# A change to a kernel

A Trainium2 kernel in Tile. Each change is traced through the code before it is run; then its result is given, and at the end why.

## The kernel

This version passes the check below. Parts that the changes do not touch are left out, as marked.

~~~python
from contextlib import ExitStack
from itertools import cycle
import concourse.bass as bass
import concourse.tile as tile
from concourse import mybir
from concourse.masks import make_identity
from concourse._compat import with_exitstack
F32 = mybir.dt.float32
AF = mybir.ActivationFunctionType
ALU = mybir.AluOpType
BF16 = mybir.dt.bfloat16
F16 = mybir.dt.float16
I32 = mybir.dt.int32
AX = mybir.AxisListType
P = 128
CW = 512
GW = 32
NQ = P // GW
HALF = P // 2
ROW = 520
LEAD = 3, 4
EH = 8
SEG = 4
WAKE = 14
LISTED = 2
LN_EPS = 1e-5
SUM_EPS = 1e-5
SLOPE = 0.01
LEAST_SCORE = -8872.0
LEAST_LOGIT = -88.0
LATE = 10, 11, 16
OWN = 1, 6, 7, 8, 12, 13, 14, 15, 17, 18
def list_rooms(n_blocks):
    rooms = [0, 8, 7, 6, 5, 5] + 6 * [4]
    return (rooms + n_blocks * [3])[:n_blocks]
@with_exitstack
def kernel_body(
# ... lines 38 to 44 left out
    b2: bass.AP,
    W_sa: bass.AP,
    a_sa: bass.AP,
    W_gcnb: bass.AP,
# ... lines 49 to 53 left out
):
    nc = tc.nc
    NP, D = x.shape
    HID = W1.shape[1]
    NB = NP // P
    KD = D // P
    chunks = [(c0, min(CW, NP - c0)) for c0 in range(0, NP, CW)]
    back = [(c0, CW) for c0 in range(NP - CW, NP % CW - 1, -CW)]
    if NP % CW:
        back.append((0, NP % CW))
    listed_chunks = back[:LISTED]
    ND = listed_chunks[-1][0]
    dense_chunks = [(c0, min(CW, ND - c0)) for c0 in range(0, ND, CW)]
    made_order = []
    for k, c in enumerate(dense_chunks):
        for c0, w in (c, *listed_chunks[k : k + 1]):
            made_order += range(c0 // P, (c0 + w) // P)
    place = {i: n for n, i in enumerate(made_order)}
    NG = NP // GW
    rooms = list_rooms(NB)
    extra = [int(i in OWN) for i in range(NB)]
    first = [2 * sum(rooms[:i]) for i in range(NB)]
    NL = 2 * sum(rooms)
    keep = ctx.enter_context(tc.tile_pool(name="keep", bufs=1))
    dram = ctx.enter_context(tc.tile_pool(name="dram", bufs=1, space=bass.MemoryType.DRAM))
    psA = ctx.enter_context(tc.tile_pool(name="psA", bufs=4, space=bass.MemoryType.PSUM))
    psB = ctx.enter_context(tc.tile_pool(name="psB", bufs=4, space=bass.MemoryType.PSUM))
    def bank(pool, name):
        return pool.tile([P, CW], F32, tag="bank", name=name)
    def kept(shape, name, dtype=F32):
        return keep.tile(shape, dtype, tag=name, name=name)
    ident = kept([P, P], "ident")
    make_identity(nc, ident)
    ones = kept([P, 1], "ones")
    nc.vector.memset(ones, 1.0)
    eps = kept([P, 1], "eps")
    nc.vector.memset(eps, LN_EPS)
    root = kept([P, 1], "root")
    nc.scalar.activation(root, eps, AF.Sqrt)
    awake = bank(psB, "awake")
    for _ in range(WAKE):
        nc.tensor.matmul(awake[:, :P], ident, ident, start=True, stop=True)
    W_sa_sb = kept([P, KD, D], "W_sa_sb")
    bab_row = kept([P, 2], "bab_row")
    w_own = kept([P, 2, D], "w_own")
    node = [kept([P, 3], f"node{i}") for i in range(NB)]
    s_left = {}
    s_hub = kept([P, P], "s_hub")
    x1_dram = [dram.tile([P, D], F32, tag=f"x1_{i}", name=f"x1_{i}") for i in range(NB)]
    h_dram = dram.tile([NP, ROW], F32, tag="h_rows", name="h_rows")
    g_dram = dram.tile([NP, HID], F32, tag="g_rows", name="g_rows")
    w_dram = dram.tile([2, D], F32, tag="w_scores", name="w_scores")
    row_h = kept([P, NL], "row_h", I32)
    row_a = kept([P, NL], "row_a", I32)
    overflow = kept([P, 1], "overflow", I32)
    ae = [
        kept([P, 2 * (r + extra[i]), 2 * GW], f"ae{i}") if r else None for i, r in enumerate(rooms)
    ]
    def segments(i):
        r = rooms[i] + extra[i]
        n = -(-r // SEG)
        cuts = [-(-r * k // n) for k in range(n + 1)]
        return list(zip(cuts, cuts[1:]))
    hubp = ctx.enter_context(tc.tile_pool(name="hubp", bufs=6))
    a_hub = hubp.tile([P, NB, P], F32, tag="a_hub", name="a_hub", bufs=1)
    es_hub = hubp.tile([P, P], F32, tag="es", name="es_hub", bufs=1)
    NR = 12
    GR = 24
    AE_PER = 2
    rows = [
        hubp.tile([P, 2, ROW], F32, tag=f"rows{k}", name=f"rows{k}", bufs=1) for k in range(NR // 2)
    ]
    hrow = [t[:, k, :] for t in rows for k in range(2)]
    def made_row(i):
        return hrow[place[i] % NR]
    for t in rows:
        nc.vector.memset(t[:, :, D:], 0.0)
    def gather(dst, table, rows, last):
        return nc.gpsimd.indirect_dma_start(
            out=dst, out_offset=None, in_=table,
            in_offset=bass.IndirectOffsetOnAxis(ap=rows, axis=0),
            bounds_check=last, oob_is_err=False,
        )
    adj_groups = adjT.rearrange("j (b i) -> (j b) i", i=GW)
    listed, fetched = set(), [0] * NB
    def gather_adj():
        order = []
        for n, (c0, w) in enumerate(back):
            order += range(c0 // P, (c0 + w) // P)[:: 1 if n < LISTED else -1]
        for i in order:
            if not i:
                continue
            r = rooms[i]
            for k0, k1 in segments(i):
                for q in range(2):
                    for k in range(max(k0, extra[i]), k1):
                        while (i, q) not in listed:
                            yield None
                        f = first[i] + q * r + k - extra[i]
                        fetched[i] += 1
                        yield gather(
                            ae[i][:, 2 * k0 + q * (k1 - k0) + k - k0, :GW], adj_groups,
                            row_a[:, f : f + 1], NP * NG - 1,
                        )
    def load_own(i):
        n = segments(i)[0][1]
        for h in range(2):
            rows = slice(i * P + h * HALF, i * P + (h + 1) * HALF)
            nc.scalar.dma_start(
                ae[i][h * HALF : (h + 1) * HALF, 0 : n + 1 : n, :GW],
                adjT[rows, rows].rearrange("j (q i) -> j q i", i=GW),
            )
    columns = gather_adj()
    def pace(g, matmul):
        tc.add_manual_dep(
            g.ins, matmul.ins.name,
            mybir.DependencyInfo(mybir.DependencyClass.Sync, mybir.DependencyReason.DATA),
            reason="pace",
        )
    def gather_behind(matmul):
        g = next(columns, None)
        if g is not None:
            pace(g, matmul)
    def queued(*insts):
        behind = ExitStack()
        for inst in insts:
            if inst is not None:
                behind.enter_context(tc.issue_after(inst.ins))
        return behind
    def ln_relu(dst, src, pool, name, stats_behind=(), root_behind=(), relu_behind=()):
        stats = pool.tile([P, 6], F32, tag="bn6", name=f"bn_{name}", bufs=3)
        with queued(*stats_behind):
            nc.vector.bn_stats(stats, src)
        ln = pool.tile([P, 5], F32, tag="ln5", name=f"ln_{name}", bufs=3)
        nc.vector.bn_aggr(ln[:, 0:2], stats)
        with queued(*root_behind):
            nc.scalar.activation(ln[:, 2:3], ln[:, 1:2], AF.Sqrt, bias=eps)
        nc.vector.reciprocal(ln[:, 3:4], ln[:, 2:3])
        scaled = nc.vector.scalar_tensor_tensor(
            ln[:, 4:5], ln[:, 0:1], -1.0, ln[:, 3:4], op0=ALU.mult, op1=ALU.mult
        )
        with queued(*relu_behind):
            made = nc.scalar.activation(dst, src, AF.Relu, bias=ln[:, 4:5], scale=ln[:, 3:4])
        return scaled, made
    def masked_exp(e, adj):
        nc.vector.scalar_tensor_tensor(e, e, SLOPE, e, op0=ALU.mult, op1=ALU.max)
        done = nc.scalar.activation(e, e, AF.Exp, scale=-1.0)
        nc.vector.scalar_tensor_tensor(e, adj, 0.0, e, op0=ALU.not_equal, op1=ALU.mult)
        return done
    def scores(e, s_l, s_r):
        nc.vector.tensor_scalar(e, s_l, s_r, LEAST_SCORE, op0=ALU.add, op1=ALU.max)
    with (
        tc.tile_pool(name="l0", bufs=1) as l0,
        tc.tile_pool(name="l0w", bufs=2) as l0w,
        tc.tile_pool(name="adjp", bufs=4) as adjp,
    ):
        def load_adj(j, c, name, n=1):
            c0, w = c
            t = adjp.tile([P, 2 * CW], F32, tag="adj", name=f"{name}_{c0}_{j}")
            t = t[:, : n * w].rearrange("p (k i) -> p k i", i=w)
            rows = adjT[j * P : (j + n) * P, c0 : c0 + w]
            nc.sync.dma_start(t, rows.rearrange("(k p) i -> p k i", p=P))
            return t
        NU = D // HID
        u = [hrow[i // NU][:, i % NU * HID : (i % NU + 1) * HID] for i in range(NB)]
        free = -(-NB // NU)
        W1_sb = hrow[free][:, :D].rearrange("p (k f) -> p k f", f=HID)
        hTs = [t[:, :D].rearrange("p (k n) -> p k n", n=P) for t in hrow[free + 1 : free + 3]]
        b1_col = l0.tile([HID, 1], F32, tag="b1_col", name="b1_col")
        b2_row = l0.tile([P, D], F32, tag="b2_row", name="b2_row")
        W2_sb = l0.tile([HID, D], F32, tag="W2_sb", name="W2_sb")
        w_rows = l0.tile([P, 2, D], F32, tag="w_rows", name="w_rows")
        nc.scalar.dma_start(b1_col, b1)
        HUB_LOADS = 5
        def load_hub(k):
            rows = slice(k * NB // HUB_LOADS * P, (k + 1) * NB // HUB_LOADS * P)
            nc.scalar.dma_start(
                a_hub[:, k * NB // HUB_LOADS : (k + 1) * NB // HUB_LOADS, :],
                adjT[rows, :P].rearrange("(j p) i -> p j i", p=P),
            )
        def load_weights():
            nc.scalar.dma_start(W2_sb, W2)
            nc.scalar.dma_start(b2_row, b2.partition_broadcast(P))
            nc.scalar.dma_start(W_sa_sb, W_sa.rearrange("(k p) f -> p k f", p=P))
            nc.scalar.dma_start(w_own, w_self.partition_broadcast(P))
            nc.scalar.dma_start(bab_row, b_ab.partition_broadcast(P))
        g = {}
        xs, hs = {}, {}
        x_loaded, scaled, h_turned, u_made = {}, {}, {}, {}
        def load_x(i):
            xs[i] = l0w.tile([P, D], F32, tag="x", name=f"x_{i}", bufs=5)
            x_loaded[i] = nc.sync.dma_start(xs[i], x[i * P : (i + 1) * P, :])
        def normalize(i):
            hs[i] = l0w.tile([P, D], F32, tag="h", name=f"h_{i}", bufs=GR // NU)
            with tc.high_priority():
                scaled[i], _ = ln_relu(
                    hs[i], xs.pop(i), l0w, f"a{i}", [scaled.get(i - 2)],
                    [h_turned.get(i - 3), u_made.get(i - 4)],
                    [h_turned.get(i - 2), u_made.get(i - 3)],
                )
        def turn_h(i):
            h = hs.pop(i)
            pt = bank(psB, f"pt_{i}")
            for k in range(KD):
                nc.tensor.transpose(pt[:, k * P : (k + 1) * P], h[:, k * P : (k + 1) * P], ident)
            hs[i] = hTs[i % 2]
            h_turned[i] = nc.scalar.copy(hs[i].rearrange("p k n -> p (k n)"), pt)
        def make_u(i):
            hT = hs.pop(i)
            pu = bank(psB, f"pu_{i}")
            for k in range(KD):
                nc.tensor.matmul(
                    pu[:, :HID], hT[:, k, :], W1_sb[:, k, :], start=(k == 0), stop=(k == KD - 1)
                )
            u_made[i] = nc.scalar.copy(u[i], pu[:, :HID])
        def make_g(c, acc):
            c0, w = c
            n = w // P
            gT = l0w.tile([HID, CW], F32, tag="gT", name=f"gT_{c0}", bufs=3)
            relu = nc.scalar.activation(gT[:, :w], acc[:, :w], AF.Relu, bias=b1_col)
            pg = bank(psB, f"pg_{c0}")
            for b in range(w // P):
                nc.tensor.transpose(pg[:, b * P : (b + 1) * P], gT[:, b * P : (b + 1) * P], ident)
            gs = l0.tile([P, n, HID], F32, tag=f"g{c0}", name=f"g{c0}")
# ... lines 278 to 283 left out
        def kept0(shape, name, dtype):
            return l0.tile(shape, dtype, tag=name, name=name)
        MG = CW // GW
        NT = NB + 1
        begin = kept0([P, MG, NB], "begin", BF16)
        apart = kept0([P, NQ], "apart", BF16)
        before = kept0([P, P], "before", BF16)
# ... lines 291 to 299 left out
        def make_constants():
# ... lines 301 to 310 left out
            for t, op, base in ((before, ALU.is_gt, 0), (shift, ALU.is_equal, -1)):
# ... lines 312 to 315 left out
                )
            yield
            nc.vector.memset(lower, 1.0)
            nc.gpsimd.affine_select(
                lower, lower, pattern=[[0, 1]], compare_op=ALU.is_ge, fill=0.0, base=-HALF,
                channel_multiplier=1,
            )
# ... lines 323 to 326 left out
            tc.add_manual_dep(
# ... lines 328 to 332 left out
            nc.gpsimd.memset(limit[:, :NQ], float(2 * NP))
            for r in sorted(set(rooms[1:])):
                i0, n = rooms.index(r), rooms.count(r)
                cols = slice(first[i0], first[i0] + n * 2 * r)
# ... lines 337 to 344 left out
                )
            yield
            for t, by in ((place_col, -float(HALF)), (group_col, 2.0)):
                nc.vector.scalar_tensor_tensor(
                    t, lower.to_broadcast([P, NL]), by, t, op0=ALU.mult, op1=ALU.add
                )
            yield
            for t in ae[1:]:
                nc.gpsimd.memset(t[:, :, :GW], 0.0)
            behind.close()
        def make_lists(nth, most):
            c0, w = back[nth]
            g0, n = c0 // GW, w // GW
            def small(shape, name, dtype, bufs=2):
                return l0w.tile(shape, dtype, tag=name, name=f"{name}_{c0}", bufs=bufs)
            flag = small([P, MG, NB], "flag", BF16)
            nc.vector.tensor_scalar(flag[:, :n, :], most[:, :n, :], 0.0, None, op0=ALU.is_gt)
            for b in range(w // P):
                if extra[c0 // P + b]:
                    groups = slice(b * NQ, (b + 1) * NQ)
                    own = flag[:, groups, c0 // P + b]
                    nc.vector.tensor_tensor(own, own, apart, ALU.mult)
            upto = small([P, MG, NB], "upto", BF16)
            flat = "p b j -> p (b j)"
            nc.vector.tensor_tensor_scan(
                upto[:, :n, :].rearrange(flat), begin[:, :n, :].rearrange(flat),
                flag[:, :n, :].rearrange(flat), 0.0, op0=ALU.mult, op1=ALU.add,
            )
            count = small([P, MG], "count", BF16)
# ... lines 374 to 378 left out
            )
            yield
            p_off = bank(psB, f"p_off_{c0}")
            nc.tensor.matmul(p_off[:, :n], before, count[:, :n], start=True, stop=True)
            nc.tensor.matmul(p_off[:, MG : MG + n], every, count[:, :n], start=True, stop=True)
            offset = small([P, MG], "offset", F32)
            nc.vector.tensor_copy(offset[:, :n], p_off[:, :n])
            nc.vector.tensor_tensor(
                size[:, g0 : g0 + n], p_off[:, MG : MG + n], limit[:, g0 : g0 + n], ALU.is_gt
            )
            step = steps[nth % 2]
            p_sh = bank(psB, f"p_sh_{c0}")
            nc.tensor.matmul(
# ... lines 392 to 396 left out
            )
            yield
            batches = []
            for i in range(c0 // P, (c0 + w) // P):
                for q in range(2 if rooms[i] else 0):
                    if not batches or sum(rooms[k] for k, _ in batches[-1]) + rooms[i] > CW // NT:
                        batches.append([])
                    batches[-1].append((i, q))
            for batch in batches:
                col = {}
# ... lines 407 to 410 left out
                f0 = first[batch[0][0]] + batch[0][1] * rooms[batch[0][0]]
                at = l0w.tile([P, CW // NT, 2, HALF], BF16, tag="at", name=f"at_{f0}")
                for i, q in batch:
                    r, k = rooms[i], col[i, q]
                    for h in range(2):
                        b = NQ * i + 2 * h + q - g0
                        nc.vector.tensor_scalar(
                            at[:, k : k + r, h, :],
                            place_row[:, : r * HALF].rearrange("p (k m) -> p k m", m=HALF),
                            offset[:, b : b + 1], None, op0=ALU.is_ge,
                        )
                    yield
                yield
                pl = bank(psB, f"p_list_{f0}")
                plv = pl[:, : m * NT].rearrange("p (c j) -> p c j", j=NT)
                for i, q in batch:
                    for k in range(col[i, q], col[i, q] + rooms[i]):
                        for h in range(2):
                            nc.tensor.matmul(
                                plv[h * HALF : (h + 1) * HALF, k, :], at[:, k, h, :],
                                step[:, NQ * i + 2 * h + q - g0, :], start=True, stop=True,
                            )
                yield
                past = l0w.tile([P, CW // NT, NB], BF16, tag="past", name=f"past_{f0}", bufs=1)
                nc.vector.tensor_tensor(
# ... lines 436 to 438 left out
                jb = l0w.tile([P, CW // NT], F32, tag="jb", name=f"jb_{f0}")
                nc.vector.tensor_reduce(jb[:, :m], past[:, :m, :], axis=AX.X, op=ALU.add)
                nc.vector.scalar_tensor_tensor(
                    jb[:, :m], jb[:, :m], float(P), plv[:, :, NB], op0=ALU.mult, op1=ALU.add
                )
                nc.vector.tensor_scalar(
                    row_h[:, f0 : f0 + m], jb[:, :m], float(NP - 1), None, op0=ALU.min
                )
                nc.vector.scalar_tensor_tensor(
                    row_a[:, f0 : f0 + m], jb[:, :m], float(NG), group_col[:, f0 : f0 + m],
                    op0=ALU.mult, op1=ALU.add,
                )
                listed.update(batch)
                yield
        for i in range(4):
            load_x(i)
            if i == 1:
                nc.sync.dma_start(W1_sb, W1.rearrange("(k p) f -> p k f", p=P))
        for i in range(3):
            normalize(i)
# ... lines 459 to 462 left out
        for n, c in enumerate(back):
# ... lines 464 to 466 left out
            most = l0w.tile([P, MG, NB], F32, tag="most", name=f"most_{c0}")
            for j in range(NB):
# ... lines 469 to 477 left out
                if j % per == 0:
                    with queued(x_loaded[min(j + 4, NB - 1)] if n == 0 else None):
                        tile_a = load_adj(j, c, "a1", min(per, NB - j))
                a = tile_a[:, j % per, :]
                added = nc.tensor.matmul(
                    acc[:, :w], u[j], a[:, :w], start=(j == 0), stop=(j == NB - 1)
                )
                both = 2 if n else 1
                if j % both == 0:
                    tiles = tile_a[:, j % per : j % per + both, :]
                    with queued(scaled[min(j + 3, NB - 1)] if n == 0 else None):
                        nc.vector.tensor_reduce(
                            most[:, : w // GW, j : j + both],
# ... lines 491 to 493 left out
                if j >= 2:
                    next(lists, None)
                if j % 4 if w == CW else j % 2:
                    gather_behind(added)
                if n == 0 and j % 2 == 0:
                    with queued(scaled[min(j + 3, NB - 1)]):
                        next(constants, None)
            for work in (lists, constants):
                for _ in work:
                    pass
            chunk_end = make_g(c, acc)
            with tc.issue_after(chunk_end.ins):
# ... lines 506 to 509 left out
                for i in OWN:
                    if n and c0 <= i * P < c0 + w:
                        load_own(i)
            lists = make_lists(n, most)
            next(lists)
        for s in range(2):
            a_row = l0w.tile([P, D], F32, tag="h", name=f"a_row_{s}", bufs=GR // NU)
            nc.scalar.dma_start(a_row, a_sa[s * D : (s + 1) * D].partition_broadcast(P))
            col = l0w.tile([P, KD], F32, tag="w_col", name=f"w_col_{s}")
            pw = bank(psB, f"pw_{s}")
            for k in range(KD):
                junk = l0w.tile([P, D], BF16, tag="junk", name=f"junk_w_{s}_{k}", bufs=1)
                nc.vector.scalar_tensor_tensor(
                    junk, W_sa_sb[:, k, :], 1.0, a_row, op0=ALU.mult, op1=ALU.mult,
                    accum_out=col[:, k : k + 1],
                )
                nc.tensor.transpose(
                    pw[:, k * P : (k + 1) * P], col[:, k : k + 1].to_broadcast([P, P]), ident
                )
            nc.vector.tensor_copy(w_rows[:, s, :], pw)
# ... lines 530 to 532 left out
        def score(i, h, s, into):
            junk = l0w.tile([P, D], BF16, tag="junk", name=f"junk_{i}_{s}", bufs=1)
            return nc.vector.scalar_tensor_tensor(
                junk, h, 1.0, w_rows[:, s, :], op0=ALU.mult, op1=ALU.mult, accum_out=into
            )
        def own_logits(i, h, junk):
            for s in range(2):
                nc.vector.scalar_tensor_tensor(
                    junk, h[:, :D], 1.0, w_own[:, s, :], op0=ALU.mult, op1=ALU.mult,
                    accum_out=node[i][:, 1 + s : 2 + s],
                )
            nc.vector.tensor_tensor(node[i][:, 1:3], node[i][:, 1:3], bab_row, ALU.add)
        def store_row(i):
            nc.sync.dma_start(h_dram[i * P : (i + 1) * P, :], made_row(i))
        def make_h1(c, sT, last):
            c0, w = c
            blocks = list(range(c0 // P, (c0 + w) // P))
            fetch = iter(blocks)
            def load_next():
                for i in fetch:
                    xs[i] = l0w.tile([P, D], F32, tag="x", name=f"xb_{i}", bufs=5)
                    nc.sync.dma_start(xs[i], x[i * P : (i + 1) * P, :])
                    with queued(last_row[1] if last else None):
                        nc.vector.tensor_tensor(xs[i], xs[i], b2_row, ALU.add)
                    break
            load_next()
            load_next()
            yield
            for b, i in enumerate(blocks):
                load_next()
                x1 = xs.pop(i)
                while place[i] - NR >= len(e_added):
                    next(hubs)
                with tc.high_priority():
                    px = bank(psB, f"px_{i}")
                    last_row[2] = nc.tensor.matmul(
                        px, sT[:, b * P : (b + 1) * P], W2_sb, start=True, stop=True
                    )
                    nc.vector.tensor_tensor(x1, px, x1, ALU.add)
                    nc.scalar.dma_start(x1_dram[i], x1)
                    h = made_row(i)
                    _, last_row[0] = ln_relu(h[:, :D], x1, l0w, f"b{i}")
                    score(i, h[:, :D], 1, h[:, D : D + 1])
                if c0:
                    rows_made.add(i)
                yield
                last_row[1] = score(i, made_row(i)[:, :D], 0, node[i][:, 0:1])
                unstored.append(i)
                if last or len(unstored) > 3:
                    store_row(unstored.pop(0))
                if not extra[i] and i not in LATE:
                    own_logits(
                        i, made_row(i),
                        l0w.tile([P, D], BF16, tag="junk", name=f"junk_{i}", bufs=1),
                    )
                if b == 1 and unturned:
                    unturned.pop()()
                yield
            unturned.append(lambda: turn_logits(c0, w))
            if last:
                unturned.pop()()
            yield
        def turn_logits(c0, w):
            n = w // P
            blocks = range(c0 // P, (c0 + w) // P)
            pl = bank(psB, f"pl_{c0}")
            for b, i in enumerate(blocks):
                nc.tensor.transpose(
                    pl[:, b * P : (b + 1) * P], node[i][:, 0:1].to_broadcast([P, P]), ident
                )
            left = kept([P, n, 2 * GW], f"s_left{c0}")
            plv = pl[:, :w].rearrange("p (b i) -> p b i", i=P)
            nc.scalar.copy(left[:HALF], plv[:HALF, :, :HALF])
            nc.scalar.copy(left[HALF:], plv[HALF:, :, HALF:])
            if c0 == 0:
                nc.scalar.copy(s_hub, pl[:, :P])
            for b, i in enumerate(blocks):
                s_left[i] = left[:, b, :]
            rows_made.update(blocks)
        rows_made, unstored, unturned = set(), [], []
        last_row = [None, None, None]
        def add_hubs():
            def add(k, i, s, n):
                nc.tensor.matmul(
                    acc_hub[k], s, made_row(i)[:, :D], start=(n == 0), stop=(n == NB - 1)
                )
            for n, i in enumerate(made_order):
                while i not in rows_made:
                    yield
                add(0, i, a_hub[:, i, :], n)
                if i not in e_hub:
                    make_e_hub()
                yield
                if n:
                    before_i = made_order[n - 1]
                    add(1, before_i, e_hub[before_i], n - 1)
                    e_added.add(before_i)
                    yield
            add(1, made_order[-1], e_hub[made_order[-1]], NB - 1)
        e_hub, e_added, last_e = {}, set(), [None, None]
        def make_e_hub():
            n = len(e_hub)
            if n == NB:
                return
            i = made_order[n]
            if i not in rows_made or n - len(e_added) >= EH:
                return
            e = e_hub[i] = hubp.tile([P, P], F32, tag="e_hub", name=f"e_hub_{i}", bufs=EH)
            scores(e, s_hub, made_row(i)[:, D : D + 1])
            last_e[0] = masked_exp(e, a_hub[:, i, :])
            if n == 0:
                last_e[1] = nc.vector.tensor_copy(es_hub, e)
            else:
                last_e[1] = nc.vector.tensor_tensor(es_hub, es_hub, e, ALU.add)
        def slots():
            for c0, w in listed_chunks:
                for i in range(c0 // P, (c0 + w) // P):
                    for k in range(rooms[i]):
                        for q in range(2):
                            yield first[i] + q * rooms[i] + k
        g_slots, g_rows, g_taken, g_tile = slots(), {}, [], [None]
        def gather_g(n):
            for f in g_slots:
                k = len(g_taken) % NU
                if not k:
                    g_tile[0] = l0w.tile([P, D], F32, tag="h", name=f"g_row_{f}", bufs=GR // NU)
                t = g_tile[0][:, k * HID : (k + 1) * HID]
                g_taken.append(f)
                gather(t, g_dram[:, :], row_h[:, f : f + 1], NP - 1)
                g_rows[f] = t
                n -= 1
                if not n:
                    break
        def list_sums():
            for c0, w in listed_chunks:
                acc = bank(psB, f"acc_s_{c0}")
                for b, i in enumerate(range(c0 // P, (c0 + w) // P)):
                    r = rooms[i] + extra[i]
                    assert fetched[i] == 2 * rooms[i]
                    for k0, k1 in segments(i):
                        for kk in range(k0, k1):
                            for q in range(2):
                                if kk < extra[i]:
                                    t = g[i]
                                else:
                                    t = g_rows.pop(first[i] + q * rooms[i] + kk - extra[i])
                                for h in range(2):
                                    half_p = slice(h * HALF, (h + 1) * HALF)
                                    part = slice((2 * h + q) * GW, (2 * h + q + 1) * GW)
                                    nc.tensor.matmul(
                                        acc[part, b * P : (b + 1) * P],
                                        ae[i][half_p, 2 * k0 + q * (k1 - k0) + kk - k0, :GW],
                                        t[half_p, :], start=(kk == 0), stop=(kk == r - 1),
                                    )
                    gather_g(2 * rooms[i])
                    yield
                s = l0w.tile([P, CW], F32, tag="x", name=f"s_{c0}", bufs=5)
                nc.scalar.copy(s[:, :w], acc[:, :w])
                yield
                pt = bank(psB, f"pt_s_{c0}")
                for b in range(w // P):
                    nc.tensor.transpose(
                        pt[:, b * P : (b + 1) * P], s[:, b * P : (b + 1) * P], ident
                    )
                sT = l0w.tile([HID, CW], F32, tag="gT", name=f"sT_{c0}", bufs=3)
                nc.scalar.copy(sT[:, :w], pt[:, :w])
                late.append(make_h1((c0, w), sT, False))
                yield
        late, hubs = [], add_hubs()
        def next_late():
            while late:
                try:
                    next(late[0])
                    return
                except StopIteration:
                    late.pop(0)
        QUIET = 6
        SUMS = {1: (12, 14, 16, 18, 19, 25), 2: (14, 16, 18, 20, 21, 25)}
        summing = list_sums()
        gather_g(GR)
        order = [i for c0, w in back for i in range(c0 // P, (c0 + w) // P)]
        for c, (c0, w) in enumerate(dense_chunks):
            last = c == len(dense_chunks) - 1
            acc = bank(psA, f"acc_g_{c0}")
            per = 2 * CW // w
            for n, j in enumerate(order):
                if n % per == 0:
                    a = load_adj(j, (c0, w), "a2", min(per, NB - n))
                added = nc.tensor.matmul(
                    acc[:, :w], g[j], a[:, n % per, :], start=(n == 0), stop=(n == NB - 1)
                )
                if c == 0 and n >= 2:
                    next(lists, None)
                with queued(added):
                    if n in SUMS.get(c, ()):
                        next(summing)
                    elif c and n % 4:
                        gather_behind(added)
                    if n > 2 and (n % 2 or (c in (2, 3) and n % 4 == 2)):
                        with queued(last_e[0] if last and n < 8 else None):
                            next_late()
                    if last and n >= NB - QUIET:
                        continue
                    if c > 1 and n % 3 == 2:
                        next(hubs)
                    elif c > 1 and (n > 8 if last else n % 3 == 1):
                        with queued(last_row[0] if last else None):
                            make_e_hub()
            if c == 0:
                for _ in lists:
                    pass
                nc.vector.tensor_reduce(overflow, size, axis=AX.X, op=ALU.max)
            if last:
                with queued(last_e[0]):
                    nc.scalar.activation(root, eps, AF.Sqrt)
                while late:
                    next_late()
            sT = l0w.tile([HID, CW], F32, tag="gT", name=f"sT_{c0}", bufs=3)
            nc.scalar.copy(sT[:, :w], acc[:, :w])
            late.append(make_h1((c0, w), sT, last))
        while late:
            next_late()
        for turn_last in unturned:
            turn_last()
        for i in unstored:
            store_row(i)
    late_w = ctx.enter_context(tc.tile_pool(name="late_w", bufs=1))
    W_g_sb = late_w.tile([P, KD, D + 2], F32, tag="W_g_sb", name="W_g_sb")
    bg_row = late_w.tile([P, D], F32, tag="bg_row", name="bg_row")
    WH = (D + 2) // 2
    nc.sync.dma_start(W_g_sb[:, :, :D], W_gcnb.rearrange("(k p) f -> p k f", p=P))
    nc.sync.dma_start(W_g_sb[:, :, D:], w_sum)
    nc.sync.dma_start(bg_row, b_gcnb.partition_broadcast(P))
    with queued(*last_row):
        for _ in hubs:
            pass
    def finish(pool, i, p_a, p_b, esum, cuts=(0, D)):
        x1 = pool.tile([P, D], F32, tag="x1", name=f"x1b_{i}")
        nc.sync.dma_start(x1, x1_dram[i])
        f = pool.tile([P, 3], F32, tag="f", name=f"f_{i}")
        nc.vector.tensor_scalar(f[:, 0:1], esum, SUM_EPS, None, op0=ALU.add)
        nc.vector.tensor_tensor(f[:, 1:3], p_b[1][:, WH - 2 : WH], node[i][:, 1:3], ALU.add)
        nc.vector.tensor_scalar(f[:, 1:3], f[:, 1:3], LEAST_LOGIT, None, op0=ALU.max)
        nc.scalar.activation(f[:, 1:3], f[:, 1:3], AF.Exp, scale=-1.0)
        nc.vector.tensor_scalar(f[:, 1:3], f[:, 1:3], 1.0, None, op0=ALU.add)
        r = pool.tile([P, 3], F32, tag="r", name=f"r_{i}")
        nc.vector.reciprocal(r, f)
        nc.vector.tensor_tensor(f[:, 0:1], r[:, 0:1], r[:, 1:2], ALU.mult)
        vb = pool.tile([P, D], F32, tag="vb", name=f"vb_{i}")
        nc.vector.tensor_tensor(vb[:, WH:], p_b[1][:, : D - WH], bg_row[:, WH:], ALU.add)
        read_b = nc.vector.tensor_tensor(vb[:, :WH], p_b[0][:, :WH], bg_row[:, :WH], ALU.add)
        va = pool.tile([P, D], F32, tag="va", name=f"va_{i}")
        for c0, c1 in zip(cuts, cuts[1:]):
            a, b = va[:, c0:c1], vb[:, c0:c1]
            read_a = nc.scalar.activation(a, p_a[:, c0:c1], AF.Copy, scale=f[:, 0:1])
            nc.vector.scalar_tensor_tensor(b, b, r[:, 2:3], a, op0=ALU.mult, op1=ALU.add)
            nc.scalar.activation(a, b, AF.Tanh, scale=0.5)
            nc.vector.scalar_tensor_tensor(a, a, 0.5, x1[:, c0:c1], op0=ALU.mult, op1=ALU.add)
            nc.sync.dma_start(out[i * P : (i + 1) * P, c0:c1], a)
        return read_a, read_b
    with tc.tile_pool(name="spw", bufs=2) as spw:
        gathered, combined = [None], []
        own = [
            spw.tile([P, 2, ROW], F32, tag=f"hr{k}", name=f"hr{k}", bufs=1) for k in range(10)
# ... lines 797 to 799 left out
        def fetch_ae(n):
            for _ in range(n):
                with queued(gathered[0]):
                    gathered[0] = next(columns, None) or gathered[0]
        def attend(i, seg):
            r = rooms[i]
# ... lines 806 to 809 left out
            if k0 == 0:
                taken[i] = {"es": spw.tile([P, 2, GW], F32, tag="es", name=f"es_{i}")}
# ... lines 812 to 816 left out
            for k in range(n):
                if k0 + k < extra[i]:
                    h = spw.tile([P, ROW], F32, tag="h_own", name=f"h_own_{i}", bufs=3)
                    nc.sync.dma_start(h, h_dram[i * P : (i + 1) * P, :])
                    hr.append(h.unsqueeze(1).to_broadcast([P, 2, ROW]))
                    lists = ()
                else:
                    hr.append(next(pairs))
                    lists = range(2)
                for q in lists:
# ... lines 827 to 831 left out
                    lead = LEAD[i < NB - 8]
                    if k0 + k + q == extra[i] and len(combined) >= lead:
                        pace(gathered[0], combined[-lead])
                nc.vector.tensor_tensor(
# ... lines 836 to 841 left out
            if k0:
                part = spw.tile([P, 2, GW], F32, tag="part", name=f"part_{i}_{k0}")
# ... lines 844 to 848 left out
            elif extra[i]:
                own_logits(i, hr[0][:, 0, :], spw.tile([P, D], BF16, tag="junk", name=f"junk_{i}"))
# ... lines 851 to 867 left out
        def turn(i, ty, both_engines):
            tyT = spw.tile([P, KD, 2, P], F32, tag="tyT", name=f"tyT_{i}")
# ... lines 870 to 888 left out
        def add_up(i, es, p_s):
            if i:
                for h in range(2):
                    half_p = slice(h * HALF, (h + 1) * HALF)
                    last = nc.tensor.matmul(
                        p_s[half_p, :], es[half_p].rearrange("p q i -> p (q i)"), ones[half_p],
                        start=True, stop=True,
                    )
            else:
                last = nc.tensor.matmul(p_s, es, ones, start=True, stop=True)
            return last
# ... lines 900 to 922 left out
        def copy_out(i, acc, both_engines=False):
            ty = [spw.tile([P, D], F32, tag=f"ty{h}", name=f"ty_{i}_{h}") for h in range(2)]
            copied = nc.scalar.copy(ty[0], acc[0])
            if both_engines:
                nc.vector.tensor_copy(ty[1], acc[1])
            else:
                copied = nc.scalar.copy(ty[1], acc[1])
            return ty, copied
# ... lines 931 to 933 left out
        def own_of(i, inst):
            with queued(inst):
                own_logits(i, made_row(i), a_hub[:, :KD, :].rearrange("p k i -> p (k i)"))
# ... lines 937 to 947 left out
        ty, last = copy_out(NB - 1, taken[NB - 1]["acc"])
# ... lines 949 to 1001 left out
    with tc.If(over > 0):
        with (
            tc.tile_pool(name="again", bufs=1) as again,
            tc.tile_pool(name="again_w", bufs=2) as again_w,
        ):
            W2_sb = again.tile([HID, D], F32, tag="W2_again", name="W2_again")
            nc.sync.dma_start(W2_sb, W2)
            b2_row = again.tile([P, D], F32, tag="b2_again", name="b2_again")
            nc.sync.dma_start(b2_row, b2.partition_broadcast(P))
            nc.vector.tensor_scalar(b2_row, b2_row, 0.5, None, op0=ALU.add)
            w_rows = again.tile([P, 2, D], F32, tag="w_again", name="w_again")
            for s in range(2):
                nc.sync.dma_start(w_rows[:, s, :], w_dram[s, :].partition_broadcast(P))
            gs = again.tile([P, NB, HID], F32, tag="g_again", name="g_again")
            nc.sync.dma_start(gs, g_dram.rearrange("(j p) f -> p j f", p=P))
            def load_some(j, c0, w, name):
                t = again_w.tile([P, CW], F32, tag="adj", name=f"{name}_{c0}_{j}")
                nc.sync.dma_start(t[:, :w], adjT[j * P : (j + 1) * P, c0 : c0 + w])
                return t
            for c0, w in listed_chunks:
# ... lines 1022 to 1027 left out
                sT = again_w.tile([HID, CW], F32, tag="sT", name=f"sT_again_{c0}", bufs=1)
                nc.scalar.copy(sT[:, :w], acc[:, :w])
                for b in range(w // P):
                    i = c0 // P + b
                    x1 = again_w.tile([P, D], F32, tag="x1", name=f"x1_again_{i}")
# ... lines 1033 to 1040 left out
                    h = again_w.tile([P, ROW], F32, tag="h", name=f"h_again_{i}")
                    nc.vector.memset(h[:, D:], 0.0)
                    ln_relu(h[:, :D], x1, again_w, f"again{i}")
                    for s, into in ((1, h[:, D : D + 1]), (0, node[i][:, 0:1])):
                        junk = again_w.tile([P, D], BF16, tag="junk", name=f"junk_again_{i}_{s}", bufs=1)
# ... lines 1046 to 1050 left out
                    own_logits(
                        i, h, again_w.tile([P, D], BF16, tag="junk", name=f"junk_again_{i}", bufs=1)
                    )
        with (
            tc.tile_pool(name="l1", bufs=1) as l1,
            tc.tile_pool(name="l1w", bufs=2) as l1w,
        ):
            xh = [t[:, : D + 1] for t in hrow]
            for i in range(NR, NB):
                xh.append(l1.tile([P, D + 1], F32, tag=f"xh{i}", name=f"xh{i}"))
            for i in range(NB):
                nc.sync.dma_start(xh[i], h_dram[i * P : (i + 1) * P, : D + 1])
            def load_all(j, c, name):
                c0, w = chunks[c]
                t = l1w.tile([P, CW], F32, tag="adj", name=f"{name}_{c}_{j}")
                nc.sync.dma_start(t[:, :w], adjT[j * P : (j + 1) * P, c0 : c0 + w])
                return t
            def to_sbuf(c, acc, tag):
                w = chunks[c][1]
                t = l1.tile([P, KD, CW], F32, tag=tag, name=f"{tag}_{c}")
                for k in range(KD):
                    if k % 2:
                        nc.vector.tensor_copy(t[:, k, :w], acc[k][:, :w])
                    else:
                        nc.scalar.copy(t[:, k, :w], acc[k][:, :w])
                return t
            for c in range(len(chunks)):
# ... lines 1078 to 1085 left out
                s_all = l1w.tile([P, CW], F32, tag="s_all", name=f"s_all_{c}")
# ... lines 1087 to 1097 left out
                esum = l1w.tile([P, CW], F32, tag="esum", name=f"esumd_{c}", bufs=1)
                nc.vector.memset(esum, 0.0)
                for j in range(NB):
                    a = load_all(j, c, "a4")
                    e = l1w.tile([P, CW], F32, tag="e", name=f"e_{c}_{j}", bufs=1)
# ... lines 1103 to 1130 left out
def kernel(**inputs):
# ... lines 1132 to 1162 left out
    args = [
        nc.dram_tensor(k, v.shape, _mybir.dt.from_np(v.dtype), kind="ExternalInput").ap()
        for k, v in arrays.items()
    ]
    args.append(nc.dram_tensor("out_0_dram", (n_pad, d), F32, kind="ExternalOutput").ap())
# ... lines 1168 to 1172 left out
~~~

## The check

Each version is built for the chip and then run in the instruction-level simulator with its race detector on. The run must end, and the outputs must be finite and agree with the reference within bounds. A version can fail by a data race, a semaphore race, a deadlock, NaN or inf, wrong values, a read of memory that it has not written, or a refusal by the build. The simulator fills memory that was never written with NaN and refuses most reads of bytes that still belong to an earlier tile. Tile gives a tile its slot at its first write; tiles of one tag take their slots in the order in which the code first writes them, while other ready work may be reordered; a deadlock over slots is found when the kernel is built. The race detector takes semaphore waits and drains, with what follows from them, as order. Queue order serves between TensorE's matmuls and transposes, except in the row-tile case below; on another engine it does not order a compute instruction's write after an earlier compute instruction's read, whatever the distance. It also counts as data races, when nothing orders them, two engines on one PSUM bank and 32-partition quadrant, reads included; two matmuls from different row tiles of one tiling mode into one bank and quadrant; and two Pool instructions in which different Q7 cores both read or both write the same 16 partitions, the cores being counted from each operand's start partition. A wait on an engine's compute instruction covers its earlier compute instructions. Most reads of SBUF or PSUM bytes last written under another tensor's name are refused, padding included.

## Change 1, to the kernel above

~~~diff
--- before.py
+++ after.py
@@ -26,6 +26,7 @@
 LN_EPS = 1e-5
 SUM_EPS = 1e-5
 SLOPE = 0.01
+STEEP = 200.0
 LEAST_SCORE = -8872.0
 LEAST_LOGIT = -88.0
 LATE = 10, 11, 16
@@ -93,7 +94,6 @@
     awake = bank(psB, "awake")
     for _ in range(WAKE):
         nc.tensor.matmul(awake[:, :P], ident, ident, start=True, stop=True)
-    W_sa_sb = kept([P, KD, D], "W_sa_sb")
     bab_row = kept([P, 2], "bab_row")
     w_own = kept([P, 2, D], "w_own")
     node = [kept([P, 3], f"node{i}") for i in range(NB)]
@@ -205,7 +205,7 @@
     with (
         tc.tile_pool(name="l0", bufs=1) as l0,
         tc.tile_pool(name="l0w", bufs=2) as l0w,
-        tc.tile_pool(name="adjp", bufs=4) as adjp,
+        tc.tile_pool(name="adjp", bufs=6) as adjp,
     ):
         def load_adj(j, c, name, n=1):
             c0, w = c
@@ -218,6 +218,7 @@
         u = [hrow[i // NU][:, i % NU * HID : (i % NU + 1) * HID] for i in range(NB)]
         free = -(-NB // NU)
         W1_sb = hrow[free][:, :D].rearrange("p (k f) -> p k f", f=HID)
+        W_sa_early = [t[:, :D] for t in hrow[NR - KD :]]
         hTs = [t[:, :D].rearrange("p (k n) -> p k n", n=P) for t in hrow[free + 1 : free + 3]]
         b1_col = l0.tile([HID, 1], F32, tag="b1_col", name="b1_col")
         b2_row = l0.tile([P, D], F32, tag="b2_row", name="b2_row")
@@ -234,7 +235,8 @@
         def load_weights():
             nc.scalar.dma_start(W2_sb, W2)
             nc.scalar.dma_start(b2_row, b2.partition_broadcast(P))
-            nc.scalar.dma_start(W_sa_sb, W_sa.rearrange("(k p) f -> p k f", p=P))
+            for k, t in enumerate(W_sa_early):
+                nc.scalar.dma_start(t, W_sa[k * P : (k + 1) * P, :])
             nc.scalar.dma_start(w_own, w_self.partition_broadcast(P))
             nc.scalar.dma_start(bab_row, b_ab.partition_broadcast(P))
         g = {}
@@ -382,7 +384,9 @@
             nc.tensor.matmul(p_off[:, :n], before, count[:, :n], start=True, stop=True)
             nc.tensor.matmul(p_off[:, MG : MG + n], every, count[:, :n], start=True, stop=True)
             offset = small([P, MG], "offset", F32)
-            nc.vector.tensor_copy(offset[:, :n], p_off[:, :n])
+            nc.vector.tensor_scalar(
+                offset[:, :n], p_off[:, :n], -STEEP, 0.5 * STEEP, op0=ALU.mult, op1=ALU.add
+            )
             nc.vector.tensor_tensor(
                 size[:, g0 : g0 + n], p_off[:, MG : MG + n], limit[:, g0 : g0 + n], ALU.is_gt
             )
@@ -414,13 +418,12 @@
                     r, k = rooms[i], col[i, q]
                     for h in range(2):
                         b = NQ * i + 2 * h + q - g0
-                        nc.vector.tensor_scalar(
+                        nc.scalar.activation(
                             at[:, k : k + r, h, :],
                             place_row[:, : r * HALF].rearrange("p (k m) -> p k m", m=HALF),
-                            offset[:, b : b + 1], None, op0=ALU.is_ge,
+                            AF.Sigmoid, bias=offset[:, b : b + 1], scale=STEEP,
                         )
                     yield
-                yield
                 pl = bank(psB, f"p_list_{f0}")
                 plv = pl[:, : m * NT].rearrange("p (c j) -> p c j", j=NT)
                 for i, q in batch:
@@ -520,7 +523,7 @@
             for k in range(KD):
                 junk = l0w.tile([P, D], BF16, tag="junk", name=f"junk_w_{s}_{k}", bufs=1)
                 nc.vector.scalar_tensor_tensor(
-                    junk, W_sa_sb[:, k, :], 1.0, a_row, op0=ALU.mult, op1=ALU.mult,
+                    junk, W_sa_early[k], 1.0, a_row, op0=ALU.mult, op1=ALU.mult,
                     accum_out=col[:, k : k + 1],
                 )
                 nc.tensor.transpose(
@@ -585,16 +588,8 @@
                         i, made_row(i),
                         l0w.tile([P, D], BF16, tag="junk", name=f"junk_{i}", bufs=1),
                     )
-                if b == 1 and unturned:
-                    unturned.pop()()
                 yield
-            unturned.append(lambda: turn_logits(c0, w))
-            if last:
-                unturned.pop()()
-            yield
-        def turn_logits(c0, w):
             n = w // P
-            blocks = range(c0 // P, (c0 + w) // P)
             pl = bank(psB, f"pl_{c0}")
             for b, i in enumerate(blocks):
                 nc.tensor.transpose(
@@ -609,7 +604,8 @@
             for b, i in enumerate(blocks):
                 s_left[i] = left[:, b, :]
             rows_made.update(blocks)
-        rows_made, unstored, unturned = set(), [], []
+            yield
+        rows_made, unstored = set(), []
         last_row = [None, None, None]
         def add_hubs():
             def add(k, i, s, n):
@@ -688,7 +684,6 @@
                     yield
                 s = l0w.tile([P, CW], F32, tag="x", name=f"s_{c0}", bufs=5)
                 nc.scalar.copy(s[:, :w], acc[:, :w])
-                yield
                 pt = bank(psB, f"pt_s_{c0}")
                 for b in range(w // P):
                     nc.tensor.transpose(
@@ -707,7 +702,7 @@
                 except StopIteration:
                     late.pop(0)
         QUIET = 6
-        SUMS = {1: (12, 14, 16, 18, 19, 25), 2: (14, 16, 18, 20, 21, 25)}
+        SUMS = {1: (14, 16, 18, 20, 24), 2: (16, 18, 20, 22, 25)}
         summing = list_sums()
         gather_g(GR)
         order = [i for c0, w in back for i in range(c0 // P, (c0 + w) // P)]
@@ -723,21 +718,20 @@
                 )
                 if c == 0 and n >= 2:
                     next(lists, None)
-                with queued(added):
-                    if n in SUMS.get(c, ()):
-                        next(summing)
-                    elif c and n % 4:
-                        gather_behind(added)
-                    if n > 2 and (n % 2 or (c in (2, 3) and n % 4 == 2)):
-                        with queued(last_e[0] if last and n < 8 else None):
-                            next_late()
-                    if last and n >= NB - QUIET:
-                        continue
-                    if c > 1 and n % 3 == 2:
-                        next(hubs)
-                    elif c > 1 and (n > 8 if last else n % 3 == 1):
-                        with queued(last_row[0] if last else None):
-                            make_e_hub()
+                if n in SUMS.get(c, ()):
+                    next(summing)
+                elif c and n % 4:
+                    gather_behind(added)
+                if n % 2 or (c in (2, 3) and n % 4 == 2):
+                    with queued(last_e[0] if last and n < 8 else None):
+                        next_late()
+                if last and n >= NB - QUIET:
+                    continue
+                if c > 1 and n % 3 == 2:
+                    next(hubs)
+                elif c > 1 and (n > 8 if last else n % 3 == 1):
+                    with queued(last_row[0] if last else None):
+                        make_e_hub()
             if c == 0:
                 for _ in lists:
                     pass
@@ -752,16 +746,16 @@
             late.append(make_h1((c0, w), sT, last))
         while late:
             next_late()
-        for turn_last in unturned:
-            turn_last()
         for i in unstored:
             store_row(i)
     late_w = ctx.enter_context(tc.tile_pool(name="late_w", bufs=1))
     W_g_sb = late_w.tile([P, KD, D + 2], F32, tag="W_g_sb", name="W_g_sb")
+    W_sa_sb = late_w.tile([P, KD, D], F32, tag="W_sa_sb", name="W_sa_sb")
     bg_row = late_w.tile([P, D], F32, tag="bg_row", name="bg_row")
     WH = (D + 2) // 2
     nc.sync.dma_start(W_g_sb[:, :, :D], W_gcnb.rearrange("(k p) f -> p k f", p=P))
     nc.sync.dma_start(W_g_sb[:, :, D:], w_sum)
+    nc.sync.dma_start(W_sa_sb, W_sa.rearrange("(k p) f -> p k f", p=P))
     nc.sync.dma_start(bg_row, b_gcnb.partition_broadcast(P))
     with queued(*last_row):
         for _ in hubs:
~~~

### Trace

1. Hunks in order.
 - `STEEP = 200.0` is a new constant.
 - `W_sa_sb` leaves pool `keep`.
 - `adjp` goes from 4 to 6 bufs.
 - `W_sa_early` views `hrow[NR - KD :]`, and `load_weights` fills it with KD DMAs.
 - `offset` is now `-STEEP * p_off + 0.5 * STEEP`.
 - `at` is made by a ScalarE Sigmoid, and one `yield` goes.
 - The `w_rows` products read `W_sa_early[k]`.
 - `turn_logits` is folded into `make_h1`, and `unturned` goes.
 - `list_sums` loses a yield, and `SUMS` has five entries per chunk.
 - `queued(added)` goes, as does the `n > 2` guard.
 - `W_sa_sb` is a `late_w` tile with its own DMA.

2. Sizes. `pt` in `turn_h` is one bank of KD*P columns and is copied to `hTs` of D columns. With `ROW = 520`, D is 512 and KD is 4. `u[i]` is a quarter row when HID is 128, so NU = 4. NB is not printed. The index 25 in `SUMS` must occur, and c reaches at least 3 before the last chunk; NB = 26 fits: `back` has six chunks of 512 and one of 256, and `dense_chunks` has five with a last of 256.

3. Space. `W_sa_sb` was 4*512*4 = 8192 bytes per partition. The two extra adj tiles are 2*1024*4 = 8192. During `l0` the sum is unchanged. Afterwards `keep` is 8192 smaller and `late_w` 8192 larger, again equal. No growth.

4. Who else uses hrow 8 to 11? `free` = ceil(26/4) = 7, so u takes rows 0 to 6, W1 row 7 and `hTs` rows 8 and 9. `W_sa_early` is rows 8, 9, 10 and 11, so rows 8 and 9 are shared with `hTs`. Does a later `turn_h` overwrite W_sa? `turn_h` writes and `make_u` reads `hTs` for making u, and `acc` consumes `u[j]` first in chunk n == 0; all u must exist by its last matmul. If `load_weights()` stands behind that chunk, Tile orders its DMAs after the last `make_u` read. Its call is in a left-out line. The printed `with tc.issue_after(chunk_end.ins):` block holds other ScalarE-queue loads (`load_own`) and has four left-out lines at its head, but the call cannot be placed from print. This stays an open risk.

5. The other end of those rows. The readers are the `junk, W_sa_early[k]` products, traced after the `back` loop and before the dense loop. The next writer of rows 8 to 11 is `make_h1` through `made_row(i)` with place 8 to 11, traced in c >= 2. The write follows the read in program order, so Tile makes the WAR wait. The padding memset touches only `D:`, and the views stop at D. The bytes are read under the same tile names that the DMAs wrote.

6. DMA shapes: `W_sa[k*P:(k+1)*P, :]` is [128, 512] into [128, 512]. The old rearrange `(k p) f -> p k f` put the same rows in slice k. Contents are equal.

7. Late `W_sa_sb`: allocated and loaded by `nc.sync.dma_start(W_sa_sb, ...)` before `spw` opens. The printed early reader was changed. Lines of `weigh`/`turn` are left out; they come after the load. It reuses l0 space, which is released after its accessors, and the DMA writes the whole tile.

8. Sigmoid argument: 200*place - 200*offset + 100 = 200*(place - offset + 0.5). For integers with place >= offset it is at least 100, which gives 1. With place = offset - 1 it is -100, about 4e-44, which is below bf16's smallest subnormal and so becomes 0. An offset of thousands gives around -6e5: the product and sum are exact in fp32 and the result saturates to 0. So the mask equals `is_ge` if `place_row` is integral. The offsets are counts, products of `before` and `count`. `place_row` is filled in a left-out line; its comparison against a count, and its `(k m)` layout, suggest an integer ramp.

9. Legality. ScalarE writes bf16 to SBUF, legal. The bias is a [128,1] fp32 SBUF operand. `offset` is a VectorE result read from PSUM with immediates, one PSUM input. Does another printed line read `offset` in its old meaning? `size` reads `p_off` directly. Sigmoid sits in another table set; the Trainium skill says in its ScalarE page that the compiler puts in the load, so only time is lost.

10. The `yield` removed before `pl`: are counts relied on? `next(lists, None)` tolerates the end, and each chunk drains `lists`. `listed.update(batch)` comes sooner, which only helps `columns`.

11. `make_h1` yields: 1 + 2*4 + 1 = 10 before and after. `blocks`, `w` and `c0` are local. The transposes into `pl` read `node[i][:, 0:1]` of all the chunk's blocks, written by `score(..., 0, ...)` before. `s_hub` is written before `rows_made.update(blocks)` for c0 = 0, so `make_e_hub` never reads it unwritten.

12. Can `while place[i] - NR >= len(e_added): next(hubs)` spin? Place 12 is reached after places 0 to 11 are in `rows_made`, and place 0 now enters earlier than before. The last, place 25, needs 14 added, and 0 to 24 are made. It ends. The guard also forces both hub reads of place p-12 before its row is overwritten.

13. `list_sums`: four block yields and one after `late.append` make 5 per chunk, 10 in all; `SUMS` calls it 5 + 5 times. No StopIteration. Appends fall at c=1 n=24 and c=2 n=25, before dense1 and dense2, matching `made_order`.

14. `assert fetched[i] == 2 * rooms[i]`: sums now start at n = 14 rather than 12, and each block is reached with at least one more gather behind it (second block: 11 against 10). Never fewer.

15. Does `columns` run dry, leaving `gathered[0]` None? It holds 2*97 = 194 gathers. The back loop gives at most 19*5 + 13 = 108 and the dense loop 17 + 16 + 19 + 19 = 71, so 179. At least 15 remain.

16. Slots. `late` calls: c=1 makes 13. listed0 gets one at n=25, and c=2 makes 19, matching 9 + 10. The three `gT` slots hold no more open tiles than before. `s_` and `pt_s` are now written and read in one go. `acc_s` keeps one psB bank as before.

17. Removing `queued(added)` drops only NoSync edges on one engine; data waits come from Tile. `pace` keeps its Sync edge. `last_e` and `last_row` queues remain.

18. Weighing. Nothing printed fails. The riskiest new access is W_sa in rows 8 and 9, shared with `hTs`. The row reuse afterwards closes by the program order of the `junk` products before `make_h1`; the earlier side hangs on the unseen place of `load_weights()`. Second is the integrality of `place_row`. A failure of either would be wrong values. The forecast is a pass.

Verdict before the run: it passes the check (chance of passing: 84 in 100).

### Result

The version passed the check. It also gave the right result on a Trainium2 chip.

## Why change 1 passed

A near version was refused by the build:

~~~text
ValueError: Not enough space for pool "adjp" with 80 kb per partition, max_allocated=0 in MemoryType.SB. There was 16.15625 kb per partition left
  Pool allocated at kernel.py:208
  line 1169, in kernel: kernel_body(tc, *args)
~~~

From that version to this one (the hunks that bear on the fault; 8 others are left out):

~~~diff
--- before.py
+++ after.py
@@ -94,5 +95,4 @@
     for _ in range(WAKE):
         nc.tensor.matmul(awake[:, :P], ident, ident, start=True, stop=True)
-    W_sa_sb = kept([P, KD, D], "W_sa_sb")
     bab_row = kept([P, 2], "bab_row")
     w_own = kept([P, 2, D], "w_own")
@@ -206,5 +206,5 @@
         tc.tile_pool(name="l0", bufs=1) as l0,
         tc.tile_pool(name="l0w", bufs=2) as l0w,
-        tc.tile_pool(name="adjp", bufs=20) as adjp,
+        tc.tile_pool(name="adjp", bufs=6) as adjp,
     ):
         def load_adj(j, c, name, n=1):
@@ -219,4 +219,5 @@
         free = -(-NB // NU)
         W1_sb = hrow[free][:, :D].rearrange("p (k f) -> p k f", f=HID)
+        W_sa_early = [t[:, :D] for t in hrow[NR - KD :]]
         hTs = [t[:, :D].rearrange("p (k n) -> p k n", n=P) for t in hrow[free + 1 : free + 3]]
         b1_col = l0.tile([HID, 1], F32, tag="b1_col", name="b1_col")
@@ -235,5 +236,6 @@
             nc.scalar.dma_start(W2_sb, W2)
             nc.scalar.dma_start(b2_row, b2.partition_broadcast(P))
-            nc.scalar.dma_start(W_sa_sb, W_sa.rearrange("(k p) f -> p k f", p=P))
+            for k, t in enumerate(W_sa_early):
+                nc.scalar.dma_start(t, W_sa[k * P : (k + 1) * P, :])
             nc.scalar.dma_start(w_own, w_self.partition_broadcast(P))
             nc.scalar.dma_start(bab_row, b_ab.partition_broadcast(P))
@@ -521,5 +524,5 @@
                 junk = l0w.tile([P, D], BF16, tag="junk", name=f"junk_w_{s}_{k}", bufs=1)
                 nc.vector.scalar_tensor_tensor(
-                    junk, W_sa_sb[:, k, :], 1.0, a_row, op0=ALU.mult, op1=ALU.mult,
+                    junk, W_sa_early[k], 1.0, a_row, op0=ALU.mult, op1=ALU.mult,
                     accum_out=col[:, k : k + 1],
                 )
@@ -753,14 +747,14 @@
         while late:
             next_late()
-        for turn_last in unturned:
-            turn_last()
         for i in unstored:
             store_row(i)
     late_w = ctx.enter_context(tc.tile_pool(name="late_w", bufs=1))
     W_g_sb = late_w.tile([P, KD, D + 2], F32, tag="W_g_sb", name="W_g_sb")
+    W_sa_sb = late_w.tile([P, KD, D], F32, tag="W_sa_sb", name="W_sa_sb")
     bg_row = late_w.tile([P, D], F32, tag="bg_row", name="bg_row")
     WH = (D + 2) // 2
     nc.sync.dma_start(W_g_sb[:, :, :D], W_gcnb.rearrange("(k p) f -> p k f", p=P))
     nc.sync.dma_start(W_g_sb[:, :, D:], w_sum)
+    nc.sync.dma_start(W_sa_sb, W_sa.rearrange("(k p) f -> p k f", p=P))
     nc.sync.dma_start(bg_row, b_gcnb.partition_broadcast(P))
     with queued(*last_row):
~~~

The easiest place to break was SBUF space, and the rule comes from the message: a pool must fit what is left when it opens. One adj tile is `[P, 2 * CW]` F32, 4096 bytes per partition. With `bufs=20`, `adjp` asks for 80 KiB, as the message says, against 16.15625 KiB left. That figure was taken with `W_sa_sb = kept([P, KD, D], "W_sa_sb")` still in `keep`. The earlier `bufs=4` needs 16 KiB and fits with 160 bytes spare.

Dropping the kept tile, 4 * 512 * 4 = 8192 bytes, raises the room to 24.15625 KiB, and `bufs=6` takes 24 KiB. The same 160 bytes remain. Six buffers with the kept tile in place would be refused by this sum (not run).

The freed bytes are safe because the early copy sits in `W_sa_early`, hrow 8 to 11. The `junk, W_sa_early[k]` products come in program order before `make_h1` refills those rows (places 8 to 11, made in c = 2), so Tile orders the write after the read. The late copy has its own tile and DMA in `late_w`, after the `l0`, `l0w` and `adjp` pools have closed.

The trace in hindsight. The forecast was right. Step 3 decided the space question: 8192 bytes out, 8192 in; the message now shows how narrow the margin was. Steps 4 and 5 carried the row sharing, step 8 the Sigmoid mask. The counts recompute: 97 rooms and 194 gathers, 108 + 71 = 179 issued at most, 13 and 19 `next_late` calls, 11 against 10 gathers before the second sum. Step 4 rested on the unseen place of `load_weights()`, step 8 on the unseen fill of `place_row`, step 7 on the unseen lines of `weigh` and `turn`, step 2 on an inferred NB of 26. The pass and the right chip result settle these for the inputs that were run.

To carry over. When a change deepens a pool of one tag, such as `adjp`, multiply its largest tile's bytes by the new `bufs` (with several tags, add up each tag's largest tile times that tag's `bufs`) and set them against what is left when that pool opens, counting what the same change frees before it. If a freed tile's data moves into shared rows, check that its last read is traced before the rows' next write.
